# A change to a kernel

A Trainium2 kernel in raw Bass. Each change is traced through the code before it is run; then its result is given, and at the end why.

## The inputs

From the reference program:

~~~python
kernel_name = 'mk_gnn_preln_d1_gnn_r8_7db78e'
~~~

The reference program's inputs, by name, type and shape:

~~~text
x: float32 [6250, 64]
src: int32 [200000]
dst: int32 [200000]
edge_attr_64: float32 [200000, 64]
L0_gnn_Wq: float32 [3, 64, 64]
L0_gnn_bq: float32 [3, 64]
L0_gnn_Wk: float32 [3, 64, 64]
L0_gnn_bk: float32 [3, 64]
L0_gnn_Wv: float32 [3, 64, 64]
L0_gnn_bv: float32 [3, 64]
L0_gnn_We: float32 [3, 64, 64]
L0_gnn_Ws: float32 [3, 64, 64]
L0_gnn_bs: float32 [3, 64]
L0_gnn_ln_gamma: float32 [2, 64]
L0_gnn_ln_beta: float32 [2, 64]
~~~

## The kernel

This version passes the check below. Parts that the changes do not touch are left out, as marked.

~~~python
from contextlib import ExitStack
import numpy as np
import concourse.bass as bass
from concourse import mybir
F32 = mybir.dt.float32
I32 = mybir.dt.int32
ALU = mybir.AluOpType
ACT = mybir.ActivationFunctionType
AX = mybir.AxisListType.X
N, E, D, LAYERS = 6250, 200000, 64, 3
P = 128
EPS = 1e-5
BLOCKS = -(-N // P)
# ... lines 14 to 25 stand in the diff
NG = 7
GROUPS = BLOCKS // NG
# ... lines 28 to 35 stand in the diff
            return ctx.enter_context(nc.sbuf_tensor(name, shape, dt))
        def sem(name):
            return ctx.enter_context(nc.semaphore(name))
        iota_i = sb("iota_i", [P, STEPS], I32)
        iota_row = sb("iota_row", [P, STEPS])
# ... lines 41 to 103 stand in the diff
        work = sb("work", [P, BLOCKS, D])
        stat = sb("stat", [P, BLOCKS])
        spread = sb("spread", [P, BLOCKS])
        deviation = sb("deviation", [P, BLOCKS])
        inverse = sb("inverse", [P, BLOCKS])
# ... lines 109 to 116 stand in the diff
        wk_sb = sb("wk_sb", [D, ZW])
        wv_sb = sb("wv_sb", [2 * D, D])
        ws_sb = sb("ws_sb", [HW, D])
        wqk = sb("wqk", [D + 1, ZW])
        gamma_sb = sb("gamma_sb", [P, D])
        beta_sb = sb("beta_sb", [P, D])
        bank = [ctx.enter_context(nc.psum_tensor(f"bank{i}", [P, 512], F32)) for i in range(8)]
        dst_row, alpha_row = bank[0], bank[1]
# ... lines 125 to 168 stand in the diff
                sp.dma_start(wk_sb[:, :], w_keys[bass.ds(l, 1), :, :].rearrange("o a b -> (o a) b")).then_inc(weights_in, 16)
            def load_out_weights(l):
                sp.dma_start(wv_sb[:, :], w_values[bass.ds(l, 1), :, :].rearrange("o a b -> (o a) b")).then_inc(s_w, 16)
                sp.dma_start(ws_sb[:, :], w_skip[bass.ds(l, 1), :, :].rearrange("o a b -> (o a) b")).then_inc(s_w, 16)
            def load_norm(l):
                sp.dma_start(gamma_sb[:, :], gamma[bass.ds(l, 1), :].partition_broadcast(P)).then_inc(s_norm, 16)
                sp.dma_start(beta_sb[:, :], beta[bass.ds(l, 1), :].partition_broadcast(P)).then_inc(s_norm, 16)
            def store_h(l):
                sp.wait_ge(h_ready, l + 1)
                sp.dma_start(node_view(h_table), hx[:, :, 0:D]).then_inc(h_stored, 16)
                sp.wait_ge(qq_ready, (l + 1) * GROUPS)
# ... lines 180 to 215 stand in the diff
                load_out_weights(l)
                load_norm(l)
                sp.wait_ge(wqk_ready, l + 1)
                sp.sem_inc(passed_sp, 1)
                load_weights(l + 1)
                edge_phase(l)
# ... lines 222 to 224 left out
            sp.wait_ge(out_ready, 1)
            whole = N // P
            sp.dma_start(out[0:whole * P, :].rearrange("(b p) d -> p b d", p=P), work[:, 0:whole, :]).then_inc(s_out, 16)
            sp.dma_start(out[whole * P:N, :], work[0:N - whole * P, whole, :]).then_inc(s_out, 16)
            sp.wait_ge(s_out, 32)
        @block.gpsimd
# ... lines 231 to 253 stand in the diff
            return t.rearrange("p (o d) -> p o d", o=1).broadcast_to([P, BLOCKS, t.shape[1]])
        @block.vector
        def _(dve):
            V = nc.vector
            def chain(name, base=0):
                n = [0]
                def step(instruction):
                    n[0] += 1
# ... lines 262 to 337 stand in the diff
                did(V.tensor_scalar(spread[:, :], stat[:, :], 1.0 / D, None, ALU.mult))
                did(V.tensor_tensor(work[:, :, :], src, spread_over(spread[:, :], D), ALU.subtract))
                did(V.tensor_tensor(new[:, :, :], work[:, :, :], work[:, :, :], ALU.mult))
                did(V.tensor_reduce(stat[:, :], new[:, :, :], AX, ALU.add))
                V.tensor_scalar(spread[:, :], stat[:, :], 1.0 / D, EPS, ALU.mult, ALU.add).then_inc(variance_ready, 1)
                dve.wait_ge(deviation_ready, n + 1)
# ... lines 344 to 353 left out
                return finish
            def keep_qq(n):
                with dve.Fori(0, GROUPS) as g:
                    dve.wait_ge(qq_done, n * GROUPS + g + 1)
                    for k, i in enumerate(range(0, NG, 3)):
                        m = min(3, NG - i)
# ... lines 360 to 384 stand in the diff
                dve.wait_ge(barred_ready, g + 1)
                dve.wait_ge(alpha_row_ready, g + 1)
                dve.sem_inc(passed_dve, 1)
                V.tensor_tensor_reduce(masked[:, u % 2, :], alpha_row[:, 0:C], barred[:, u % 2, :], 1.0, LOW, ALU.add, ALU.max,
                                       max_step[:, u:u + 1]).then_inc(max_step_ready, 1)
                dve.wait_ge(less_before_ready, g + 1)
# ... lines 391 to 430 stand in the diff
                V.reciprocal(inverse[:, :], stat[:, :]).then_inc(weights_ready, 1)
                dve.wait_ge(weights_ready, l + 1)
                dve.sem_inc(passed_dve, 1)
                with dve.Fori(0, GROUPS) as g:
                    V.tensor_tensor(mean_g[:, :, :], u_all[:, bass.ds(g * NG, NG), 0:2 * D],
                                    spread_over(inverse[:, bass.ds(g * NG, NG)], 2 * D), ALU.mult).then_inc(mean_ready, 1)
# ... lines 437 to 452 left out
            did = chain(last_dve)
# ... lines 454 to 462 left out
        def _(act):
            A = nc.scalar
            def barred_of(g, u):
                act.wait_ge(at_node_ready, g + 1)
                A.activation(barred[:, u % 2, :], at_node[:, u % 2, :], ACT.Copy, bias=LOW, scale=-LOW)\
                    .then_inc(barred_ready, 1)
            def step(g, u, ahead=True):
                act.wait_ge(less_now_ready, g + 2)
                A.activation(prob_row[:, u % 2, :], masked[:, u % 2, :], ACT.Exp, bias=less_now[:, u:u + 1])\
                    .then_inc(prob_row_ready, 1)
# ... lines 473 to 490 stand in the diff
                A.activation(wqk[:, :], bank[7][0:D + 1, 0:ZW], ACT.Copy, scale=float(D) ** -0.5).then_inc(wqk_ready, 1)
                with act.Fori(0, GROUPS) as g:
                    A.activation(hx_g[:, :, 0:D + 1], hx[:, bass.ds(g * NG, NG), 0:D + 1], ACT.Copy).then_inc(hx_g_ready, 1)
                    act.wait_ge(qt_done, n * GROUPS + g + 1)
                    A.activation(ht[0:D + 1, 0:4, :], bank[0][0:D + 1, :].rearrange("p (i n) -> p i n", n=P), ACT.Copy)
                    A.activation(ht[0:D + 1, 4:NG, :], bank[1][0:D + 1, 0:(NG - 4) * P].rearrange("p (i n) -> p i n", n=P),
# ... lines 497 to 519 left out
            outputs(LAYERS - 1)
            act.wait_ge(shifted_ready, 1)
            A.activation(exps[:, :, :], work[:, :, :], ACT.Exp).then_inc(exp_ready, 1)
            act.wait_ge(sum_ready, 1)
            A.activation(deviation[:, :], spread[:, :], ACT.Ln).then_inc(log_ready, 1)
# ... lines 525 to 595 stand in the diff
                pe.wait_ge(wqk_ready, n + 1)
                pe.sem_inc(passed_pe, 1)
                with pe.Fori(0, GROUPS) as g:
                    pe.wait_ge(hx_g_ready, n * GROUPS + g + 1)
                    for i in range(NG):
                        last = T.transpose(bank[i // 4][0:D + 1, (i % 4) * P:(i % 4 + 1) * P],
# ... lines 602 to 604 left out
                    for i in range(NG):
                        last = product(bank[2 + i // 3][:, (i % 3) * ZW:(i % 3 + 1) * ZW], ht[0:D + 1, i, :], wqk[:, :])
                    last.then_inc(qq_done, 1)
                    pe.wait_ge(qq_ready, n * GROUPS + g + 1)
            def outputs(l):
                pe.wait_ge(s_w, (l + 1) * 32)
                pe.sem_inc(passed_pe, 1)
                with pe.Fori(0, GROUPS) as g:
                    pe.wait_ge(mean_ready, l * GROUPS + g + 1)
                    for i in range(NG):
                        last = T.transpose(bank[i // 4][:, (i % 4) * P:(i % 4 + 1) * P],
# ... lines 616 to 618 left out
                    for i in range(NG):
                        last = T.transpose(bank[2 + i // 4][0:HW, (i % 4) * P:(i % 4 + 1) * P],
# ... lines 621 to 624 left out
                    for i in range(NG):
                        product(bank[4][:, i * D:(i + 1) * D], zt[:, i, :], wv_sb[:, :], True, False)
                        last = product(bank[4][:, i * D:(i + 1) * D], ht[:, i, :], ws_sb[:, :], False, True)
# ... lines 628 to 636 left out
def kernel(x, src, dst, edge_attr_64, L0_gnn_Wq, L0_gnn_bq, L0_gnn_Wk, L0_gnn_bk, L0_gnn_Wv, L0_gnn_bv, L0_gnn_We,
# ... lines 638 to 641 left out
    src, dst, edge_attr = np.asarray(src), np.asarray(dst), np.asarray(edge_attr_64)
    wq, wk, wv, we, ws = map(np.asarray, (L0_gnn_Wq, L0_gnn_Wk, L0_gnn_Wv, L0_gnn_We, L0_gnn_Ws))
    bq, bk, bv, bs = (np.asarray(b)[:, None, :] for b in (L0_gnn_bq, L0_gnn_bk, L0_gnn_bv, L0_gnn_bs))
    def turned(a):
        return a.transpose(0, 2, 1)
    dst_padded = np.concatenate([dst, np.full(EPAD - E, FAR, dst.dtype)])
# ... lines 648 to 655 stand in the diff
        "w_values": np.concatenate([wv, we], axis=1),
        "w_skip": np.concatenate([ws, bs, bv], axis=1),
        "gamma": np.asarray(L0_gnn_ln_gamma),
        "beta": np.asarray(L0_gnn_ln_beta),
    }
# ... lines 661 to 665 left out
~~~

## The check

Each version is built for the chip and then run in the instruction-level simulator with its race detector on. The run must end, and the outputs must be finite and agree with the reference within bounds. A version can fail by a data race, a semaphore race, a deadlock, NaN or inf, wrong values, a read of memory that it has not written, or a refusal by the build. The simulator fills memory that was never written with NaN and refuses most reads of bytes that still belong to an earlier tile. The race detector takes semaphore waits and drains, with what follows from them, as order. Queue order serves between TensorE's matmuls and transposes, except in the row-tile case below; on another engine it does not order a compute instruction's write after an earlier compute instruction's read, whatever the distance. It also counts as data races, when nothing orders them, two engines on one PSUM bank and 32-partition quadrant, reads included; two matmuls from different row tiles of one tiling mode into one bank and quadrant; and two Pool instructions in which different Q7 cores both read or both write the same 16 partitions, the cores being counted from each operand's start partition. A wait on an engine's compute instruction covers its earlier compute instructions. Most reads of SBUF or PSUM bytes last written under another tensor's name are refused, padding included.

## Change 1, to the kernel above

~~~diff
--- before.py
+++ after.py
@@ -14,12 +14,17 @@
 NPAD = BLOCKS * P
 TILES = 4
 C = TILES * P
-LOG_C = C.bit_length() - 1
-SLOTS = 4
-STEPS = -(-(E // C + BLOCKS) // SLOTS) * SLOTS
-ROUNDS = STEPS // SLOTS
-SAMPLE = 32
-EPAD = P * BLOCKS * SAMPLE
+CHUNKS = 392
+SLOTS = 8
+ROUNDS = CHUNKS // SLOTS
+EPAD = CHUNKS * C
+ROWS = EPAD // P
+ROW_BLOCKS = -(-ROWS // P)
+CHUNK_BLOCKS = -(-CHUNKS // P)
+ROW_GROUPS = -(-ROW_BLOCKS // 4)
+STEPS = CHUNKS + BLOCKS - 1
+BODY = 4
+LATE = 4
 FAR = 1 << 20
 ZW = 2 * D + 1
 HW = D + 2
@@ -28,8 +33,8 @@
 LOW = -1e30
 NORM_OPS, MEAN_OPS = 7, 1
 LOWER = -1e35
-assert EPAD >= E + C and GROUPS * NG == BLOCKS
-def program(nc, x, ends, dst_rows, edge_attr, wq_t, w_keys, w_values, w_skip, gamma, beta, out):
+assert EPAD >= E and CHUNKS % SLOTS == 0 and STEPS % BODY == 0 and GROUPS * NG == BLOCKS
+def program(nc, x, src_rows, dst_rows, dst_last, edge_attr, wq_t, w_keys, w_values, w_skip, gamma, beta, out):
     h_table = nc.dram_tensor("h_table", (NPAD, D), F32).ap()
     with ExitStack() as ctx:
         def sb(name, shape, dt=F32):
@@ -41,63 +46,36 @@
         iota_pi = sb("iota_pi", [P, 1], I32)
         iota_p = sb("iota_p", [P, 1])
         ident = sb("ident", [P, P])
-        ones = sb("ones", [P, 1])
-        dst_all = sb("dst_all", [P, BLOCKS * SAMPLE], I32)
-        below = sb("below", [P, BLOCKS + 1, BLOCKS])
-        limits = sb("limits", [P, BLOCKS + 1])
-        limit_p = sb("limit_p", [P, 1])
-        coarse = sb("coarse", [P, BLOCKS + 1])
-        row_f = sb("row_f", [P, 1])
-        row_i = sb("row_i", [P, 1], I32)
-        window = sb("window", [P, SAMPLE], I32)
-        fine = sb("fine", [P, SAMPLE])
-        fine_n = sb("fine_n", [P, 1])
-        start_col = sb("start_col", [P, 1])
-        shift_a = sb("shift_a", [P, P])
-        shift_b = sb("shift_b", [P, P])
-        next_less = sb("next_less", [P, P])
-        less_prev = sb("less_prev", [P, P])
-        earlier = sb("earlier", [P, P])
-        n_edges = sb("n_edges", [P, 1])
-        end_col = sb("end_col", [P, 1])
-        end_step = sb("end_step", [P, 1])
-        n_i = sb("n_i", [P, 1], I32)
-        n_shifted = sb("n_shifted", [P, 1], I32)
-        n_steps = sb("n_steps", [P, 1])
-        first_step = sb("first_step", [P, 1])
-        base = sb("base", [P, 1])
-        base_step = sb("base_step", [P, 1])
-        begun = sb("begun", [P, STEPS])
-        left_f = sb("left_f", [1, STEPS])
-        left_i = sb("left_i", [1, STEPS], I32)
-        left_t = sb("left_t", [1, STEPS], I32)
-        left_n = sb("left_n", [1, STEPS])
-        step_tiles = sb("step_tiles", [1, STEPS], I32)
-        is_later = sb("is_later", [P, P])
-        at_f = sb("at_f", [1, STEPS])
-        at_c = sb("at_c", [1, STEPS])
-        step_edge = sb("step_edge", [1, STEPS], I32)
-        step_block = sb("step_block", [1, STEPS], I32)
+        rows_f = sb("rows_f", [P, 2, ROW_BLOCKS, P])
+        dst_f = sb("dst_f", [P, ROW_BLOCKS * P])
+        src_i = sb("src_i", [P, ROW_BLOCKS * P], I32)
+        last_i = sb("last_i", [P, CHUNK_BLOCKS], I32)
+        last_b = sb("last_b", [P, CHUNK_BLOCKS], I32)
+        last_f = sb("last_f", [P, CHUNK_BLOCKS])
+        chunk_i = sb("chunk_i", [P, CHUNK_BLOCKS], I32)
+        chunk_f = sb("chunk_f", [P, CHUNK_BLOCKS])
+        steps_to = sb("steps_to", [P, CHUNK_BLOCKS])
+        ones_pp = sb("ones_pp", [P, P])
+        at_chunk = sb("at_chunk", [P, STEPS])
+        step_chunk = sb("step_chunk", [1, STEPS], I32)
+        chunk_steps = sb("chunk_steps", [1, CHUNK_BLOCKS * P], I32)
         node_0 = sb("node_0", [P, STEPS])
         same = sb("same", [P, STEPS])
         cap = sb("cap", [P, STEPS])
-        pair = sb("pair", [P, SLOTS, TILES * 2], I32)
+        index = sb("index", [P, SLOTS, TILES], I32)
         z = sb("z", [P, SLOTS, TILES, ZW])
-        instead = sb("instead", [1, SLOTS * TILES], I32)
-        qq = sb("qq", [P, SLOTS, ZW])
-        rel = sb("rel", [P, SLOTS, TILES])
-        alpha = sb("alpha", [P, SLOTS, TILES])
+        rel = sb("rel", [P, BODY, TILES])
+        alpha = sb("alpha", [P, BODY, TILES])
         at_node = sb("at_node", [P, 2, C])
         barred = sb("barred", [P, 2, C])
         masked = sb("masked", [P, 2, C])
         prob_row = sb("prob_row", [P, 2, C])
         weigh = sb("weigh", [P, 2, TILES, P])
         scratch_z = sb("scratch_z", [P, TILES, ZW])
-        less_before = sb("less_before", [P, SLOTS])
-        max_step = sb("max_step", [P, SLOTS])
-        less_now = sb("less_now", [P, SLOTS])
-        rescale = sb("rescale", [P, SLOTS])
-        total = sb("total", [P, SLOTS, ZW])
+        less_before = sb("less_before", [P, BODY])
+        max_step = sb("max_step", [P, BODY])
+        less_now = sb("less_now", [P, BODY])
+        rescale = sb("rescale", [P, BODY])
         x_in = sb("x_in", [P, BLOCKS, D])
         hx = sb("hx", [P, BLOCKS, HW])
         new = sb("new", [P, BLOCKS, D])
@@ -109,8 +87,11 @@
         u_all = sb("u_all", [P, BLOCKS, ZW])
         mean_g = sb("mean_g", [P, NG, 2 * D])
         hx_g = sb("hx_g", [P, NG, HW])
-        exps = sb("exps", [P, BLOCKS, D])
+        exps = u_all[:, :, 0:D]
         qq_all = sb("qq_all", [P, BLOCKS, ZW])
+        rows_i = qq_all[:, :, :].rearrange("p b d -> p (b d)")[:, 0:2 * ROW_BLOCKS * P].bitcast(I32)\
+            .rearrange("p (k b e) -> p k b e", k=2, e=P)
+        over = work[:, :, :].rearrange("p b d -> p (b d)")[:, 0:CHUNK_BLOCKS * STEPS].rearrange("p (k s) -> p k s", s=STEPS)
         zt = sb("zt", [P, NG, P])
         ht = sb("ht", [HW, NG, P])
         wq_sb = sb("wq_sb", [D, D + 1])
@@ -125,44 +106,51 @@
         q_edge = [bank[2], bank[3]]
         sums = bank[4]
         weigh_t = bank[5]
-        s_x, s_dst, s_w, s_norm, weights_in = map(sem, (
-            "s_x", "s_dst", "s_w", "s_norm", "weights_in"))
-        s_iota, prep_dve, prep_dve2, coarse_ready, pe_prep = map(sem, (
-            "s_iota", "prep_dve", "prep_dve2", "coarse_ready", "pe_prep"))
-        row_ready, s_window, start_ready, n_steps_ready, base_ready = map(sem, (
-            "row_ready", "s_window", "start_ready", "n_steps_ready", "base_ready"))
-        begun_ready, base_step_ready, s_table, rel_ready, dst_row_ready = map(sem, (
-            "begun_ready", "base_step_ready", "s_table", "rel_ready", "dst_row_ready"))
-        at_node_ready, barred_ready, q_edge_ready, alpha_ready, alpha_row_ready = map(sem, (
-            "at_node_ready", "barred_ready", "q_edge_ready", "alpha_ready", "alpha_row_ready"))
-        max_step_ready, less_before_ready, less_now_ready, prob_row_ready, weigh_t_ready = map(sem, (
-            "max_step_ready", "less_before_ready", "less_now_ready", "prob_row_ready", "weigh_t_ready"))
-        tiles_ready, end_ready, end_step_ready, rescale_ready, weigh_ready = map(sem, (
-            "tiles_ready", "end_ready", "end_step_ready", "rescale_ready", "weigh_ready"))
-        sums_ready, total_ready, total_kept, norm_dve, variance_ready = map(sem, (
-            "sums_ready", "total_ready", "total_kept", "norm_dve", "variance_ready"))
-        deviation_ready, h_ready, h_stored, wqk_done, wqk_ready = map(sem, (
-            "deviation_ready", "h_ready", "h_stored", "wqk_done", "wqk_ready"))
-        qt_done, qt_ready, qq_done, qq_ready, mean_dve = map(sem, (
-            "qt_done", "qt_ready", "qq_done", "qq_ready", "mean_dve"))
-        mean_ready, weights_ready, hx_g_ready, hx_h_ready, zt_done = map(sem, (
-            "mean_ready", "weights_ready", "hx_g_ready", "hx_h_ready", "zt_done"))
-        zt_ready, ht_done, ht_ready, new_done, new_ready = map(sem, (
-            "zt_ready", "ht_done", "ht_ready", "new_done", "new_ready"))
-        last_dve, shifted_ready, exp_ready, sum_ready, log_ready = map(sem, (
-            "last_dve", "shifted_ready", "exp_ready", "sum_ready", "log_ready"))
-        out_ready, s_out = map(sem, (
-            "out_ready", "s_out"))
-        pair_loaded = [sem(f"pair_loaded{u}") for u in range(SLOTS)]
+        s_x, s_rows, s_last, rows_ready, rows_turned = map(sem, (
+            "s_x", "s_rows", "s_last", "rows_ready", "rows_turned"))
+        rows_kept, over_ready, steps_turned, table_dve, index_ready = map(sem, (
+            "rows_kept", "over_ready", "steps_turned", "table_dve", "index_ready"))
+        slot_free, chunk_ready, s_w, s_norm, weights_in = map(sem, (
+            "slot_free", "chunk_ready", "s_w", "s_norm", "weights_in"))
+        s_iota, prep_dve, pe_prep, s_table, rel_ready = map(sem, (
+            "s_iota", "prep_dve", "pe_prep", "s_table", "rel_ready"))
+        dst_row_ready, at_node_ready, barred_ready, q_edge_ready, alpha_ready = map(sem, (
+            "dst_row_ready", "at_node_ready", "barred_ready", "q_edge_ready", "alpha_ready"))
+        alpha_row_ready, max_step_ready, less_before_ready, less_now_ready, prob_row_ready = map(sem, (
+            "alpha_row_ready", "max_step_ready", "less_before_ready", "less_now_ready", "prob_row_ready"))
+        weigh_t_ready, rescale_ready, weigh_ready, sums_ready, total_ready = map(sem, (
+            "weigh_t_ready", "rescale_ready", "weigh_ready", "sums_ready", "total_ready"))
+        norm_dve, variance_ready, deviation_ready, h_ready, h_stored = map(sem, (
+            "norm_dve", "variance_ready", "deviation_ready", "h_ready", "h_stored"))
+        wqk_done, wqk_ready, qt_done, qt_ready, qq_done = map(sem, (
+            "wqk_done", "wqk_ready", "qt_done", "qt_ready", "qq_done"))
+        qq_ready, mean_dve, mean_ready, weights_ready, hx_g_ready = map(sem, (
+            "qq_ready", "mean_dve", "mean_ready", "weights_ready", "hx_g_ready"))
+        hx_h_ready, zt_done, zt_ready, ht_done, ht_ready = map(sem, (
+            "hx_h_ready", "zt_done", "zt_ready", "ht_done", "ht_ready"))
+        new_done, new_ready, last_dve, shifted_ready, exp_ready = map(sem, (
+            "new_done", "new_ready", "last_dve", "shifted_ready", "exp_ready"))
+        sum_ready, log_ready, out_ready, s_out = map(sem, (
+            "sum_ready", "log_ready", "out_ready", "s_out"))
         edge_loaded = [sem(f"edge_loaded{u}") for u in range(SLOTS)]
         h_loaded = [sem(f"h_loaded{u}") for u in range(SLOTS)]
         passed_sp, passed_pool, passed_dve, passed_pe = map(sem, ("passed_sp", "passed_pool", "passed_dve", "passed_pe"))
         block = ctx.enter_context(nc.Block())
+        def block_of(s, c):
+            return (s - c).with_bounds(min_val=0, max_val=BLOCKS - 1)
         def node_view(t):
             return t.rearrange("(b p) d -> p b d", p=P)
         @block.sync
         def _(sp):
-            sp.dma_start(dst_all[:, :], dst_rows.rearrange("(p k) c -> p (k c)", p=P)).then_inc(s_dst, 16)
+            whole = ROWS // P
+            for k, rows in enumerate((dst_rows, src_rows)):
+                sp.dma_start(rows_i[:, k, 0:whole, :], rows[0:whole * P, :].rearrange("(b p) e -> p b e", p=P)).then_inc(s_rows, 16)
+                sp.dma_start(rows_i[0:ROWS - whole * P, k, whole, :], rows[whole * P:ROWS, :]).then_inc(s_rows, 16)
+            whole = CHUNKS // P
+            sp.wait_ge(s_last, 1)
+            sp.dma_start(last_i[:, 0:whole], dst_last[0:whole * P, :].rearrange("(k p) o -> p (k o)", p=P),
+                         allow_slow_non_contiguous=True).then_inc(s_last, 16)
+            sp.dma_start(last_i[0:CHUNKS - whole * P, whole:whole + 1], dst_last[whole * P:CHUNKS, :]).then_inc(s_last, 16)
             sp.dma_start(x_in[:, :, :], node_view(x)).then_inc(s_x, 16)
             def load_weights(l):
                 sp.dma_start(wq_sb[:, :], wq_t[bass.ds(l, 1), :, :].rearrange("o a b -> (o a) b")).then_inc(weights_in, 16)
@@ -180,36 +168,31 @@
                 sp.sem_inc(passed_sp, 1)
                 sp.wait_ge(h_stored, (l + 1) * 16)
                 sp.sem_inc(passed_sp, 1)
-            def load_step(s, u):
-                at = sp.value_load(step_edge[0:1, bass.ds(s, 1)], min_val=0, max_val=E)
-                b = sp.value_load(step_block[0:1, bass.ds(s, 1)], min_val=0, max_val=BLOCKS - 1)
-                sp.dma_start(pair[:, u, :].rearrange("p (k o) -> p k o", o=2), ends[bass.ds(at, C), :].rearrange("(k p) o -> p k o", p=P))\
-                    .then_inc(pair_loaded[u], 16)
-                sp.dma_start(z[:, u, :, D:2 * D], edge_attr[bass.ds(at, C), :].rearrange("(k p) d -> p k d", p=P))\
+            def load_chunk(l, c, u):
+                sp.sem_inc(slot_free, 1)
+                sp.dma_start(z[:, u, :, D:2 * D], edge_attr[bass.ds(c * C, C), :].rearrange("(k p) d -> p k d", p=P))\
                     .then_inc(edge_loaded[u], 16)
-                sp.dma_start(qq[:, u, :], qq_all[:, bass.ds(b, 1), :].rearrange("p o d -> p (o d)"))\
-                    .then_inc(edge_loaded[u], 16)
-            def keep_total(l, s, u):
-                b = sp.value_load(step_block[0:1, bass.ds(s, 1)], min_val=0, max_val=BLOCKS - 1)
-                sp.wait_ge(total_ready, l * STEPS + s + 2)
-                sp.wait_ge(total_kept, (l * STEPS + s + SLOTS) * 16)
-                sp.dma_start(u_all[:, bass.ds(b, 1), :].rearrange("p o d -> p (o d)"), total[:, u, :])\
-                    .then_inc(total_kept, 16)
+            def tell_chunk(n, u):
+                sp.wait_ge(edge_loaded[u], n * 16)
+                sp.sem_inc(passed_sp, 1)
+                sp.wait_ge(h_loaded[u], n * 16 * TILES)
+                sp.sem_inc(chunk_ready, 1)
             def edge_phase(l):
                 for u in range(SLOTS):
-                    load_step(u, u)
+                    load_chunk(l, u, u)
+                for u in range(SLOTS - LATE):
+                    tell_chunk(l * ROUNDS + 1, u)
                 with sp.Fori(0, ROUNDS - 1) as r:
                     for u in range(SLOTS):
-                        s = r * SLOTS + u
-                        keep_total(l, s, u)
-                        load_step(s + SLOTS, u)
-                for u in range(SLOTS):
-                    s = STEPS - SLOTS + u
-                    keep_total(l, s, u)
+                        c = r * SLOTS + u
+                        steps = sp.value_load(chunk_steps[0:1, bass.ds(c, 1)], min_val=1, max_val=STEPS)
+                        sp.wait_ge(sums_ready, l * STEPS + steps)
+                        load_chunk(l, c + SLOTS, u)
+                        late = u + SLOTS - LATE
+                        tell_chunk(l * ROUNDS + r + 1 + late // SLOTS, late % SLOTS)
+                for u in range(SLOTS - LATE, SLOTS):
+                    tell_chunk((l + 1) * ROUNDS, u)
             load_weights(0)
-            sp.wait_ge(total_ready, 1)
-            for u in range(SLOTS):
-                sp.dma_start(u_all[:, u, :], total[:, u, :]).then_inc(total_kept, 16)
             sp.wait_ge(s_table, 1)
             store_h(0)
             with sp.Fori(0, LAYERS - 1) as l:
@@ -231,23 +214,26 @@
         def _(pool):
             pool.iota(iota_i[:, :], [[1, STEPS]], base=0, channel_multiplier=0).then_inc(s_iota, 1)
             pool.iota(iota_pi[:, :], [[0, 1]], base=0, channel_multiplier=1).then_inc(s_iota, 1)
-            pool.wait_ge(row_ready, 1)
-            pool.indirect_dma_start(window[0:BLOCKS + 1, :], None, dst_rows[:, :],
-                                    bass.IndirectOffsetOnAxis(ap=row_i[0:BLOCKS + 1, 0:1], axis=0)).then_inc(s_window, 16)
-            pool.wait_ge(tiles_ready, 1)
-            with pool.Fori(0, LAYERS) as l, pool.Fori(0, ROUNDS) as r:
-                for u in range(SLOTS):
-                    pool.wait_ge(pair_loaded[u], (l * ROUNDS + r + 1) * 16)
-                    pool.sem_inc(passed_pool, 1)
-                    tiles = pool.value_load(step_tiles[0:1, bass.ds(r * SLOTS + u, 1)], min_val=0, max_val=TILES)
-                    for j in range(TILES):
-                        with pool.If(tiles > j):
+            pool.iota(chunk_i[:, :], [[P, CHUNK_BLOCKS]], base=0, channel_multiplier=1).then_inc(s_iota, 1)
+            pool.wait_ge(rows_kept, 2 * ROW_GROUPS)
+            def index_of(c, u):
+                pool.tensor_copy(index[:, u, :], src_i[:, bass.ds(c * TILES, TILES)]).then_inc(index_ready, 1)
+            with pool.Fori(0, LAYERS) as l:
+                index_of(0, 0)
+                with pool.Fori(0, ROUNDS) as r:
+                    for u in range(SLOTS):
+                        c = r * SLOTS + u
+                        pool.wait_ge(index_ready, l * (CHUNKS + 1) + c + 1)
+                        pool.wait_ge(slot_free, l * CHUNKS + c + 1)
+                        pool.sem_inc(passed_pool, 1)
+                        for j in range(TILES):
                             pool.indirect_dma_start(z[:, u, j, 0:D], None, h_table[:, :],
-                                                    bass.IndirectOffsetOnAxis(ap=pair[:, u, 2 * j:2 * j + 1], axis=0))\
+                                                    bass.IndirectOffsetOnAxis(ap=index[:, u, j:j + 1], axis=0))\
                                 .then_inc(h_loaded[u], 16)
-                        with pool.Else():
-                            pool.dma_start(instead[0:1, u * TILES + j:u * TILES + j + 1], pair[0:1, u, 0:1])\
-                                .then_inc(h_loaded[u], 16)
+                            if j == 0:
+                                index_of(c + 1, (u + 1) % SLOTS)
+                pool.wait_ge(index_ready, (l + 1) * (CHUNKS + 1))
+                pool.sem_inc(passed_pool, 1)
         def spread_over(t, n):
             return t.rearrange("p (b o) -> p b o", o=1).broadcast_to([t.shape[0], t.shape[1], n])
         def per_block(t):
@@ -262,76 +248,46 @@
                     instruction.then_inc(name, 1)
                     dve.wait_ge(name, base + n[0])
                 return step
-            B1 = BLOCKS + 1
             did = chain(prep_dve)
-            V.memset(z[:, :, :, :], 1.0)
+            V.memset(last_i[:, :], FAR).then_inc(s_last, 1)
+            V.memset(z[:, :, :, 2 * D:ZW], 1.0)
             V.memset(hx[:, :, D:HW], 1.0)
-            V.memset(total[:, :, :], 0.0).then_inc(total_ready, 1)
+            V.memset(u_all[:, :, :], 0.0).then_inc(total_ready, 1)
             V.memset(less_now[:, :], -LOW).then_inc(less_now_ready, 1)
-            V.memset(ones[:, :], 1.0)
-            dve.wait_ge(s_iota, 2)
+            V.memset(ones_pp[:, :], 1.0)
+            dve.wait_ge(s_iota, 3)
             V.tensor_copy(iota_row[:, :], iota_i[:, :])
+            V.tensor_copy(chunk_f[:, :], chunk_i[:, :])
             did(V.tensor_copy(iota_p[:, :], iota_pi[:, :]))
-            V.tensor_scalar(limits[:, :], iota_row[:, 0:B1], float(P), None, ALU.mult)
-            V.tensor_scalar(limit_p[:, :], iota_p[:, :], float(P), None, ALU.mult)
-            V.tensor_scalar(shift_a[:, :], iota_row[:, 0:P], 1.0, None, ALU.add)
-            V.tensor_scalar(shift_b[:, :], iota_row[:, 0:P], -1.0, None, ALU.add)
-            V.tensor_scalar(earlier[:, :], iota_row[:, 0:P], iota_p[:, 0:1], None, ALU.is_gt)
-            did(V.tensor_scalar(ident[:, :], iota_row[:, 0:P], iota_p[:, 0:1], None, ALU.is_equal))
-            V.tensor_scalar(next_less[:, :], shift_a[:, :], iota_p[:, 0:1], None, ALU.is_equal)
-            V.tensor_scalar(less_prev[:, :], shift_b[:, :], iota_p[:, 0:1], None, ALU.is_equal)
-            did(V.tensor_scalar(is_later[:, :], iota_p[:, 0:1].broadcast_to([P, P]), 0.0, float(P), ALU.is_gt, ALU.mult))
-            V.tensor_tensor(next_less[:, :], next_less[:, :], ident[:, :], ALU.subtract)
-            V.tensor_tensor(less_prev[:, :], ident[:, :], less_prev[:, :], ALU.subtract)
-            dve.wait_ge(s_dst, 16)
-            samples = dst_all[:, :].rearrange("p (m c) -> p c m", c=SAMPLE)[:, 0:1, :]
-            did(V.tensor_tensor(below[:, :, :], samples.broadcast_to([P, B1, BLOCKS]),
-                                spread_over(limits[:, :], BLOCKS), ALU.is_lt))
-            V.tensor_reduce(coarse[:, :], below[:, :, :], AX, ALU.add).then_inc(coarse_ready, 1)
-            dve.wait_ge(pe_prep, 1)
-            did(V.tensor_scalar(row_f[0:B1, :], bank[0][0:B1, 0:1], -1.0, 0.0, ALU.add, ALU.max))
-            V.tensor_copy(row_i[0:B1, :], row_f[0:B1, :]).then_inc(row_ready, 1)
-            dve.wait_ge(s_window, 16)
-            did(V.tensor_scalar(fine[0:B1, :], window[0:B1, :], limit_p[0:B1, 0:1], None, ALU.is_lt))
-            did(V.tensor_reduce(fine_n[0:B1, :], fine[0:B1, :], AX, ALU.add))
-            V.scalar_tensor_tensor(start_col[0:B1, :], row_f[0:B1, :], float(SAMPLE), fine_n[0:B1, :],
-                                   ALU.mult, ALU.add).then_inc(start_ready, 1)
-            dve.wait_ge(pe_prep, 2)
-            did(V.tensor_scalar(n_edges[0:BLOCKS, :], bank[1][0:BLOCKS, 0:1], float(C - 1), None, ALU.add))
-            did(V.tensor_copy(n_i[0:BLOCKS, :], n_edges[0:BLOCKS, :]))
-            did(V.tensor_scalar(n_shifted[0:BLOCKS, :], n_i[0:BLOCKS, :], LOG_C, None, ALU.arith_shift_right))
-            V.tensor_scalar(n_steps[0:BLOCKS, :], n_shifted[0:BLOCKS, :], 1.0, None, ALU.max).then_inc(n_steps_ready, 1)
-            dve.wait_ge(pe_prep, 3)
-            did(V.tensor_copy(first_step[0:BLOCKS, :], bank[2][0:BLOCKS, 0:1]))
-            V.scalar_tensor_tensor(base[0:BLOCKS, :], first_step[0:BLOCKS, :], -float(C), start_col[0:BLOCKS, :],
-                                   ALU.mult, ALU.add).then_inc(base_ready, 1)
-            V.tensor_tensor(end_col[0:BLOCKS, :], n_edges[0:BLOCKS, :], start_col[0:BLOCKS, :], ALU.add).then_inc(end_ready, 1)
-            V.tensor_scalar(begun[0:BLOCKS, :], iota_row[0:BLOCKS, :], first_step[0:BLOCKS, 0:1], None,
-                            ALU.is_ge).then_inc(begun_ready, 1)
-            dve.wait_ge(pe_prep, 4)
-            V.tensor_copy(base_step[0:BLOCKS, :], bank[3][0:BLOCKS, 0:1]).then_inc(base_step_ready, 1)
-            V.tensor_scalar(at_c[:, :], iota_row[0:1, :], float(C), None, ALU.mult).then_inc(prep_dve2, 1)
-            dve.wait_ge(pe_prep, 5)
-            V.tensor_copy(end_step[0:BLOCKS, :], bank[6][0:BLOCKS, 0:1]).then_inc(end_step_ready, 1)
-            dve.wait_ge(pe_prep, 6)
-            dve.wait_ge(prep_dve2, 1)
-            did(V.tensor_tensor(at_f[:, :], bank[4][0:1, 0:STEPS], at_c[:, :], ALU.add))
-            did(V.tensor_scalar(at_c[:, :], at_f[:, :], float(E), None, ALU.min))
-            V.tensor_copy(step_edge[:, :], at_c[:, :])
-            dve.wait_ge(pe_prep, 7)
-            did(V.tensor_copy(node_0[:, :], bank[5][:, 0:STEPS]))
-            did(V.tensor_scalar(at_f[:, :], node_0[0:1, :], 1.0 / P, None, ALU.mult))
-            V.tensor_copy(step_block[:, :], at_f[:, :]).then_inc(s_table, 1)
+            V.tensor_scalar(ident[:, :], iota_row[:, 0:P], iota_p[:, 0:1], None, ALU.is_equal)
+            whole = ROWS // P
+            dve.wait_ge(s_rows, 64)
+            V.memset(rows_f[:, :, whole, :], 0.0).then_inc(table_dve, 1)
+            V.tensor_copy(rows_f[:, :, 0:whole, :], rows_i[:, :, 0:whole, :])
+            dve.wait_ge(table_dve, 1)
+            V.tensor_copy(rows_f[0:ROWS - whole * P, :, whole, :], rows_i[0:ROWS - whole * P, :, whole, :]).then_inc(rows_ready, 1)
+            dve.wait_ge(s_last, 33)
+            did(V.tensor_scalar(last_b[:, :], last_i[:, :], P.bit_length() - 1, None, ALU.arith_shift_right))
+            did(V.tensor_scalar(last_f[:, :], last_b[:, :], float(BLOCKS - 1), 1.0, ALU.min, ALU.add))
+            did(V.tensor_tensor(steps_to[:, :], last_f[:, :], chunk_f[:, :], ALU.add))
+            for k in range(CHUNK_BLOCKS):
+                last = V.tensor_scalar(over[:, k, :], iota_row[:, :], steps_to[:, k:k + 1], None, ALU.is_ge)
+            last.then_inc(over_ready, 1)
+            dve.wait_ge(steps_turned, 1)
+            did(V.tensor_copy(at_chunk[:, :], bank[7][:, 0:STEPS]))
+            V.tensor_copy(step_chunk[:, :], at_chunk[0:1, :])
+            V.tensor_copy(chunk_steps[:, :], bank[6][0:1, 0:CHUNK_BLOCKS * P]).then_inc(s_table, 1)
+            did(V.tensor_tensor(same[:, :], iota_row[:, :], at_chunk[:, :], ALU.subtract))
+            did(V.tensor_scalar(node_0[:, :], same[:, :], float(P), None, ALU.mult))
             did(V.tensor_tensor(same[:, 1:STEPS], node_0[:, 1:STEPS], node_0[:, 0:STEPS - 1], ALU.is_equal))
             V.memset(cap[:, 0:1], -LOWER)
             did(V.tensor_scalar(cap[:, 1:STEPS], same[:, 1:STEPS], 2 * LOWER, -LOWER, ALU.mult, ALU.add))
-            dve.wait_ge(pe_prep, 8)
-            did(V.tensor_tensor(left_f[:, :], bank[6][0:1, 0:STEPS], at_c[:, :], ALU.subtract))
-            did(V.tensor_scalar(left_n[:, :], left_f[:, :], float(P - C), None, ALU.add))
-            did(V.tensor_copy(left_i[:, :], left_n[:, :]))
-            did(V.tensor_scalar(left_t[:, :], left_i[:, :], P.bit_length() - 1, None, ALU.arith_shift_right))
-            did(V.tensor_scalar(left_f[:, :], left_t[:, :], 0.0, float(TILES), ALU.max, ALU.min))
-            V.tensor_copy(step_tiles[:, :], left_f[:, :]).then_inc(tiles_ready, 1)
+            for k, kept in enumerate((dst_f, src_i)):
+                for b in range(ROW_GROUPS):
+                    m = min(4, ROW_BLOCKS - 4 * b) * P
+                    dve.wait_ge(rows_turned, k * ROW_GROUPS + b + 1)
+                    V.tensor_copy(kept[:, 4 * b * P:4 * b * P + m], bank[b % 4][:, 0:m]).then_inc(rows_kept, 1)
+            dve.wait_ge(rows_kept, 2 * ROW_GROUPS)
             def norm(n, norms_done, src, finish):
                 did = chain(norm_dve, norms_done)
                 did(V.tensor_reduce(stat[:, :], src, AX, ALU.add))
@@ -360,25 +316,27 @@
                         last = V.tensor_copy(qq_all[:, bass.ds(g * NG + i, m), :],
                                              bank[2 + k][:, 0:m * ZW].rearrange("p (i d) -> p i d", i=m))
                     last.then_inc(qq_ready, 1)
-            def rel_of(l, r, s, u):
-                dve.wait_ge(pair_loaded[u], (l * ROUNDS + r + 1) * 16)
-                dst = pair[:, u, :].rearrange("p (j c) -> p j c", c=2)[:, :, 1]
-                V.tensor_scalar(rel[:, u, :], dst, node_0[:, bass.ds(s, 1)], None, ALU.subtract).then_inc(rel_ready, 1)
+            def chunk_of(s):
+                return dve.value_load(step_chunk[0:1, bass.ds(s, 1)], min_val=0, max_val=CHUNKS - 1)
+            def rel_of(s, u, c):
+                V.tensor_scalar(rel[:, u, :], dst_f[:, bass.ds(c * TILES, TILES)], node_0[:, bass.ds(s, 1)], None,
+                                ALU.subtract).then_inc(rel_ready, 1)
             def at_node_of(l, s, u):
                 dve.wait_ge(dst_row_ready, l * STEPS + s + 1)
                 V.tensor_scalar(at_node[:, u % 2, :], dst_row[:, 0:C], iota_p[:, 0:1], None, ALU.is_equal)\
                     .then_inc(at_node_ready, 1)
-            def alpha_of(l, r, s, u):
-                dve.wait_ge(edge_loaded[u], (l * ROUNDS + r + 1) * 32)
-                dve.wait_ge(h_loaded[u], (l * ROUNDS + r + 1) * 16 * TILES)
+            def alpha_of(l, s, u, c):
+                dve.wait_ge(chunk_ready, l * CHUNKS + c + 1)
+                slot = c % SLOTS
                 for j in range(TILES):
                     if j % 2 == 0:
                         dve.wait_ge(q_edge_ready, (l * STEPS + s) * TILES + j + 2)
-                    last = V.tensor_tensor_reduce(scratch_z[:, j, :], q_edge[j // 2][:, (j % 2) * 256:(j % 2) * 256 + ZW], z[:, u, j, :],
-                                                  1.0, 0.0, ALU.mult, ALU.add, alpha[:, u, j:j + 1])
+                    last = V.scalar_tensor_tensor(scratch_z[:, j, :], q_edge[j // 2][:, (j % 2) * 256:(j % 2) * 256 + ZW], 1.0,
+                                                  z[:, bass.ds(slot, 1), j, :].rearrange("p o d -> p (o d)"),
+                                                  ALU.mult, ALU.mult, accum_out=alpha[:, u, j:j + 1])
                 last.then_inc(alpha_ready, 1)
             def maximum_of(l, s, u):
-                g, before = l * STEPS + s, (u - 1) % SLOTS
+                g, before = l * STEPS + s, (u - 1) % BODY
                 dve.wait_ge(less_now_ready, g + 1)
                 V.tensor_scalar(less_before[:, u:u + 1], less_now[:, before:before + 1], cap[:, bass.ds(s, 1)], None, ALU.max)\
                     .then_inc(less_before_ready, 1)
@@ -391,40 +349,45 @@
                 dve.wait_ge(max_step_ready, g + 1)
                 V.scalar_tensor_tensor(less_now[:, u:u + 1], max_step[:, u:u + 1], -1.0, less_before[:, u:u + 1],
                                        ALU.mult, ALU.min).then_inc(less_now_ready, 1)
-            def total_of(l, s, u):
+            def total_of(l, s, u, c):
                 g = l * STEPS + s
-                dve.wait_ge(total_kept, (g + 1) * 16)
+                b = block_of(s, c)
+                block_sums = u_all[:, bass.ds(b, 1), :].rearrange("p o d -> p (o d)")
                 dve.wait_ge(rescale_ready, g + 1)
                 dve.wait_ge(total_ready, g + 1)
                 dve.wait_ge(sums_ready, g + 1)
-                V.scalar_tensor_tensor(total[:, u, :], total[:, (u - 1) % SLOTS, :], rescale[:, u:u + 1], sums[:, 0:ZW],
+                dve.sem_inc(passed_dve, 1)
+                V.scalar_tensor_tensor(block_sums, block_sums, rescale[:, u:u + 1], sums[:, 0:ZW],
                                        ALU.mult, ALU.add).then_inc(total_ready, 1)
-            def step(l, r, s, u, rel2=True, ahead=True, total1=True):
-                v, w = (u + 1) % SLOTS, (u + 2) % SLOTS
+            def step(l, s, u, chunk, rel2=True, ahead=True, total1=True):
                 if rel2:
-                    rel_of(l, r + (u + 2) // SLOTS, s + 2, w)
+                    rel_of(s + 2, (u + 2) % BODY, chunk[2])
                 maximum_of(l, s, u)
                 if ahead:
-                    at_node_of(l, s + 1, v)
+                    at_node_of(l, s + 1, (u + 1) % BODY)
                 if total1:
-                    total_of(l, s - 1, (u - 1) % SLOTS)
+                    total_of(l, s - 1, (u - 1) % BODY, chunk[-1])
                 if ahead:
-                    alpha_of(l, r + (u + 1) // SLOTS, s + 1, v)
+                    alpha_of(l, s + 1, (u + 1) % BODY, chunk[1])
             def edge_phase(l):
-                rel_of(l, 0, 0, 0)
-                rel_of(l, 0, 1, 1)
+                chunk = {i: chunk_of(i) for i in (0, 1, 2)}
+                rel_of(0, 0, chunk[0])
+                rel_of(1, 1, chunk[1])
                 at_node_of(l, 0, 0)
-                alpha_of(l, 0, 0, 0)
-                step(l, 0, 0, 0, total1=False)
-                with dve.Fori(0, ROUNDS - 1) as r:
-                    for i in range(1, SLOTS + 1):
-                        step(l, r + i // SLOTS, r * SLOTS + i, i % SLOTS)
-                for u in range(1, SLOTS):
-                    step(l, ROUNDS - 1, STEPS - SLOTS + u, u, rel2=u < SLOTS - 2, ahead=u < SLOTS - 1)
-                total_of(l, STEPS - 1, SLOTS - 1)
+                alpha_of(l, 0, 0, chunk[0])
+                step(l, 0, 0, chunk, total1=False)
+                with dve.Fori(0, STEPS // BODY - 1) as r:
+                    for i in range(1, BODY + 1):
+                        s = r * BODY + i
+                        step(l, s, i % BODY, {i: chunk_of(s + i) for i in (-1, 1, 2)})
+                for u in range(1, BODY):
+                    s = STEPS - BODY + u
+                    near = {i: chunk_of(s + i) for i in (-1, 1, 2) if s + i < STEPS}
+                    step(l, s, u, near, rel2=u < BODY - 2, ahead=u < BODY - 1)
+                total_of(l, STEPS - 1, BODY - 1, chunk_of(STEPS - 1))
             def outputs(l):
                 did = chain(mean_dve, l * MEAN_OPS)
-                dve.wait_ge(total_kept, ((l + 1) * STEPS + SLOTS) * 16)
+                dve.wait_ge(total_ready, (l + 1) * STEPS + 1)
                 weight = u_all[:, :, 2 * D:ZW].rearrange("p b o -> p (b o)")
                 V.tensor_scalar(hx[:, :, D + 1:HW].rearrange("p b o -> p (b o)"), weight, 0.0, None, ALU.is_gt)
                 did(V.tensor_scalar(stat[:, :], weight, 1e-30, None, ALU.max))
@@ -473,18 +436,18 @@
                 A.activation(rescale[:, u:u + 1], less_before[:, u:u + 1], ACT.Exp, bias=less_now[:, u:u + 1], scale=-1.0)\
                     .then_inc(rescale_ready, 1)
                 if ahead:
-                    barred_of(g + 1, (u + 1) % SLOTS)
+                    barred_of(g + 1, (u + 1) % BODY)
                 act.wait_ge(weigh_t_ready, g + 1)
                 A.activation(weigh[:, u % 2, :, :], weigh_t[:, 0:C].rearrange("p (j n) -> p j n", n=P), ACT.Copy)\
                     .then_inc(weigh_ready, 1)
             def edge_phase(l):
                 barred_of(l * STEPS, 0)
                 step(l * STEPS, 0)
-                with act.Fori(0, ROUNDS - 1) as r:
-                    for i in range(1, SLOTS + 1):
-                        step(l * STEPS + r * SLOTS + i, i % SLOTS)
-                for u in range(1, SLOTS):
-                    step(l * STEPS + STEPS - SLOTS + u, u, u < SLOTS - 1)
+                with act.Fori(0, STEPS // BODY - 1) as r:
+                    for i in range(1, BODY + 1):
+                        step(l * STEPS + r * BODY + i, i % BODY)
+                for u in range(1, BODY):
+                    step(l * STEPS + STEPS - BODY + u, u, u < BODY - 1)
             def make_qq(n):
                 act.wait_ge(h_ready, n + 1)
                 act.wait_ge(wqk_done, n + 1)
@@ -525,71 +488,77 @@
         @block.tensor
         def _(pe):
             T = nc.tensor
-            B1 = BLOCKS + 1
             def product(out, left, right, start=True, stop=True):
                 return T.matmul(out, left, right, start=start, stop=stop)
-            pe.wait_ge(coarse_ready, 1)
-            product(bank[0][0:B1, 0:1], coarse[:, :], ones[:, :]).then_inc(pe_prep, 1)
-            pe.wait_ge(start_ready, 1)
-            product(bank[1][0:BLOCKS, 0:1], next_less[0:B1, 0:BLOCKS], start_col[0:B1, :]).then_inc(pe_prep, 1)
-            pe.wait_ge(n_steps_ready, 1)
-            product(bank[2][0:BLOCKS, 0:1], earlier[0:BLOCKS, 0:BLOCKS], n_steps[0:BLOCKS, :]).then_inc(pe_prep, 1)
-            pe.wait_ge(base_ready, 1)
-            product(bank[3][0:BLOCKS, 0:1], less_prev[0:BLOCKS, 0:BLOCKS], base[0:BLOCKS, :]).then_inc(pe_prep, 1)
-            pe.wait_ge(end_ready, 1)
-            product(bank[6][0:BLOCKS, 0:1], less_prev[0:BLOCKS, 0:BLOCKS], end_col[0:BLOCKS, :]).then_inc(pe_prep, 1)
-            pe.wait_ge(base_step_ready, 1)
-            pe.wait_ge(begun_ready, 1)
-            product(bank[4][0:1, 0:STEPS], base_step[0:BLOCKS, :], begun[0:BLOCKS, :]).then_inc(pe_prep, 1)
-            product(bank[5][:, 0:STEPS], is_later[0:BLOCKS, :], begun[0:BLOCKS, :]).then_inc(pe_prep, 1)
-            pe.wait_ge(end_step_ready, 1)
-            product(bank[6][0:1, 0:STEPS], end_step[0:BLOCKS, :], begun[0:BLOCKS, :]).then_inc(pe_prep, 1)
+            pe.wait_ge(over_ready, 1)
+            for k in range(CHUNK_BLOCKS):
+                product(bank[6][0:1, k * P:(k + 1) * P], steps_to[:, k:k + 1], ident[:, :])
+            for k in range(CHUNK_BLOCKS):
+                last = product(bank[7][:, 0:STEPS], ones_pp[:, :], over[:, k, :], k == 0, k == CHUNK_BLOCKS - 1)
+            last.then_inc(steps_turned, 1)
+            for k in range(2):
+                for b in range(ROW_GROUPS):
+                    if k:
+                        pe.wait_ge(rows_kept, b + 1)
+                    for i in range(4 * b, min(4 * b + 4, ROW_BLOCKS)):
+                        last = T.transpose(bank[b % 4][:, (i % 4) * P:(i % 4 + 1) * P], rows_f[:, k, i, :], ident[:, :])
+                    last.then_inc(rows_turned, 1)
+            pe.wait_ge(rows_kept, 2 * ROW_GROUPS)
+            def chunk_of(s):
+                return pe.value_load(step_chunk[0:1, bass.ds(s, 1)], min_val=0, max_val=CHUNKS - 1)
             def dst_row_of(g, u):
                 pe.wait_ge(rel_ready, g + 1)
                 for j in range(TILES):
                     last = T.transpose(dst_row[:, j * P:(j + 1) * P], rel[:, u, j:j + 1].broadcast_to([P, P]), ident[:, :])
                 last.then_inc(dst_row_ready, 1)
-            def q_edge_of(l, r, g, u):
+            def q_edge_of(g, u, b):
                 pe.wait_ge(at_node_ready, g + 1)
-                pe.wait_ge(edge_loaded[u], (l * ROUNDS + r + 1) * 32)
+                pe.sem_inc(passed_pe, 1)
                 for j in range(TILES):
-                    product(q_edge[j // 2][:, (j % 2) * 256:(j % 2) * 256 + ZW],
-                            at_node[:, u % 2, j * P:(j + 1) * P], qq[:, u, :]).then_inc(q_edge_ready, 1)
+                    product(q_edge[j // 2][:, (j % 2) * 256:(j % 2) * 256 + ZW], at_node[:, u % 2, j * P:(j + 1) * P],
+                            qq_all[:, bass.ds(b, 1), :].rearrange("p o d -> p (o d)")).then_inc(q_edge_ready, 1)
             def alpha_row_of(g, u):
                 pe.wait_ge(alpha_ready, g + 1)
                 for j in range(TILES):
                     last = T.transpose(alpha_row[:, j * P:(j + 1) * P], alpha[:, u, j:j + 1].broadcast_to([P, P]), ident[:, :])
                 last.then_inc(alpha_row_ready, 1)
-            def sums_of(g, u):
+            def sums_of(g, u, c):
                 pe.wait_ge(weigh_ready, g + 1)
+                slot = c % SLOTS
                 for j in range(TILES):
-                    last = product(sums[:, 0:ZW], weigh[:, u % 2, j, :], z[:, u, j, :], j == 0, j == TILES - 1)
+                    last = product(sums[:, 0:ZW], weigh[:, u % 2, j, :],
+                                   z[:, bass.ds(slot, 1), j, :].rearrange("p o d -> p (o d)"), j == 0, j == TILES - 1)
                 last.then_inc(sums_ready, 1)
-            def step(l, r, s, u, dst_row2=True, ahead=True, sums1=True):
+            def step(l, s, u, chunk, dst_row2=True, ahead=True, sums1=True):
                 g = l * STEPS + s
                 alpha_row_of(g, u)
                 if sums1:
-                    sums_of(g - 1, (u - 1) % SLOTS)
+                    sums_of(g - 1, (u - 1) % BODY, chunk[-1])
                 if ahead:
-                    q_edge_of(l, r + (u + 1) // SLOTS, g + 1, (u + 1) % SLOTS)
+                    q_edge_of(g + 1, (u + 1) % BODY, block_of(s + 1, chunk[1]))
                 pe.wait_ge(prob_row_ready, g + 1)
                 for j in range(TILES):
                     last = T.transpose(weigh_t[:, j * P:(j + 1) * P], prob_row[:, u % 2, j * P:(j + 1) * P], ident[:, :])
                 last.then_inc(weigh_t_ready, 1)
                 if dst_row2:
-                    dst_row_of(g + 2, (u + 2) % SLOTS)
+                    dst_row_of(g + 2, (u + 2) % BODY)
             def edge_phase(l):
+                chunk = {i: chunk_of(i) for i in (0, 1)}
                 dst_row_of(l * STEPS, 0)
-                q_edge_of(l, 0, l * STEPS, 0)
+                q_edge_of(l * STEPS, 0, 0)
                 dst_row_of(l * STEPS + 1, 1)
-                step(l, 0, 0, 0, sums1=False)
-                with pe.Fori(0, ROUNDS - 1) as r:
-                    for i in range(1, SLOTS + 1):
-                        step(l, r + i // SLOTS, r * SLOTS + i, i % SLOTS)
-                for u in range(1, SLOTS):
-                    step(l, ROUNDS - 1, STEPS - SLOTS + u, u, dst_row2=u < SLOTS - 2, ahead=u < SLOTS - 1)
+                step(l, 0, 0, chunk, sums1=False)
+                with pe.Fori(0, STEPS // BODY - 1) as r:
+                    for i in range(1, BODY + 1):
+                        s = r * BODY + i
+                        step(l, s, i % BODY, {i: chunk_of(s + i) for i in (-1, 1)})
+                for u in range(1, BODY):
+                    s = STEPS - BODY + u
+                    step(l, s, u, {i: chunk_of(s + i) for i in (-1, 1) if s + i < STEPS}, dst_row2=u < BODY - 2, ahead=u < BODY - 1)
+                chunk = chunk_of(STEPS - 1)
                 pe.wait_ge(total_ready, (l + 1) * STEPS)
-                sums_of(l * STEPS + STEPS - 1, SLOTS - 1)
+                pe.sem_inc(passed_pe, 1)
+                sums_of(l * STEPS + STEPS - 1, BODY - 1, chunk)
             def make_qq(n):
                 pe.wait_ge(weights_in, (n + 1) * 32)
                 product(bank[7][0:D + 1, 0:ZW], wq_sb[:, :], wk_sb[:, :]).then_inc(wqk_done, 1)
@@ -648,8 +617,9 @@
     src_padded = np.concatenate([src, np.zeros(EPAD - E, src.dtype)])
     laid = {
         "x": np.concatenate([np.asarray(x), np.zeros((NPAD - N, D), np.float32)]),
-        "ends": np.stack([src_padded, dst_padded], axis=1),
-        "dst_rows": dst_padded.reshape(-1, SAMPLE),
+        "src_rows": src_padded.reshape(ROWS, P),
+        "dst_rows": dst_padded.reshape(ROWS, P),
+        "dst_last": dst_padded[C - 1::C, None],
         "edge_attr": np.concatenate([edge_attr, np.zeros((EPAD - E, D), np.float32)]),
         "wq_t": np.concatenate([turned(wq), turned(bq)], axis=2),
         "w_keys": np.concatenate([turned(wk), turned(we), turned(bk)], axis=2),
~~~

### Trace

1. Hunks in order.
 - Constants: CHUNKS=392, SLOTS=8, ROUNDS=49, EPAD=200704, ROWS=1568, ROW_BLOCKS=13, CHUNK_BLOCKS=4, ROW_GROUPS=4, STEPS=440, BODY=4, LATE=4.
 - Buffers: old tables go. `rows_f`, `dst_f`, `src_i`, `last_*`, `steps_to`, `step_chunk`, `chunk_steps` and `index` come; `z` has 8 slots. `exps` views `u_all`, `rows_i` views `qq_all`, `over` views `work`.
 - Semaphores: `pair_loaded` and `total_kept` go; `slot_free`, `chunk_ready`, `index_ready`, `rows_*` and `s_last` come.
 - SP: table loads, `load_chunk`, `tell_chunk`. Pool: index copies, unconditional gathers.
 - DVE: new tables, `chunk_of`, `accum_out`, totals in `u_all`. ACT: BODY indices. PE: table products on banks 6 and 7, transposes on banks 0-3, dynamic operands. Host: new layouts.

2. Sizes. 440 % 4 = 0 and 392 % 8 = 0, so the assert holds. `rows_i` takes 3328 of `qq_all`'s 6321 columns; `over` takes 1760 of `work`'s 3136. Added: `rows_f` 13312, `dst_f` and `src_i` 13312, larger `z` +8256. Removed: nine [1,STEPS] rows 15840, of which two return, `exps` 12544, `below` 9800, `dst_all` 6272, `shift` and mask tables about 3 KB, `qq` and `total` 4128. The balance is downward, so space is no concern.

3. Does the step table cover each chunk and block pair? `steps_to` = c + min(dst_last>>7, 48) + 1. The chunk at step s is the number of c with `steps_to` <= s. Chunk c therefore runs from c+last[c-1] to c+last[c], and b = s-c runs from last[c-1] to last[c]. Chunk 390 ends in FAR, giving 390+49=439; chunk 391 gives 440. Step 439 sees chunks 0..390 finished, so chunk 391, block 48. Entries 392..511 hold FAR and exceed 440, so they never count. In range throughout.

4. `last_i`: DVE memset gives `s_last` 1; SP waits 1, then loads columns 0:3 and [0:8,3:4], reaching 33. The wait for 1 can be met only by the memset, since both DMAs follow it; 33 needs all three. The Trainium skill's DMA page advises a dedicated semaphore that is 0 at first DMA use, and this one is 1. That advice concerns counting, and the two waits remain unambiguous; a small doubt remains over the builder.

5. Row layout. `rows_i` gets 12 full blocks and 32 rows of the thirteenth. DVE clears `rows_f[:, :, 12, :]`, waits `table_dve`, and copies the 32 rows. Reads touch written bytes only. Transposed, `dst_f[e,row]` = dst[row*128+e]; chunk c takes columns 4c..4c+3, the same order as "(k p) d -> p k d" for `z`. The last index copy, c=392, reads columns 1568..1571 of 1664, which the zero rows filled.

6. PE table work. `over_ready` is a later DVE instruction than `ident`, `ones_pp`, `steps_to` and `rows_f`, so one wait covers all. Bank 7 accumulates four products with start only at k=0; bank 6 has four single products on disjoint columns, nothing accumulating. For k=1 the transposes wait `rows_kept >= b+1`, so DVE has left bank b. Both PE and DVE then wait for 8, before `step_chunk` is loaded as a value and before banks are reused. SP waits `s_table` for `chunk_steps`. `over` may be overwritten by the norm: `steps_turned` follows its readers.

7. SP counts. The prologue loads 8, the loop 48*8=384: 392 `slot_free` increments per layer. Tells: 4, then 384, then 4. At r=0,u=0, `late`=4 tells chunk 4; at u=4, `late`=8 tells slot 0 with count 2, chunk 8; at r=47,u=7, slot 3, chunk 387. Order is by chunk, matching DVE's `chunk_ready >= l*CHUNKS+c+1`.

8. Can SP block the pipeline? In iteration c it waits for the sums of chunk c's last step; PE issues these after `alpha_row_of` the next step, which may need chunk c+1. Chunks through c+3 are already told. Each tell needs gathers for c+4, whose slot is already free. No cycle.

9. Reuse of `z`. SP waits `sums_ready` through `steps_to[c]` before loading c+8. Sums of a step follow its alpha, so DVE and PE reads both precede the write. The ones column 2D:ZW is set once and neither transfer touches it. Across layers, `store_h` waits `h_ready`, after all sums.

10. Reuse of `index`. `index_of(c + 1, (u + 1) % SLOTS)` overwrites the slot gathered for chunk c-7. Is that gather finished? In the steady state `slot_free` for c was raised after tells 0..c-5, so yes. At c=7 in each layer, the prologue raises all eight `slot_free` before any tell: `index_of(8, 0)` follows no completion wait for chunk 0's gathers.

11. What still orders that pair: the wait for `index_ready` at c=7 is met by the copy issued after chunk 6's first gather, so all Pool work of chunk 0 precedes it. The Trainium skill says Q7 cores compute SWDGE descriptors in software, so the indices are consumed on Pool while descriptors are built, not by the data transfer. Under that account the wait covers the reads. A detector that charges the index read to the whole DMA would report a race here; this is the main doubt.

12. Totals. `block_sums` is read and written in place, with `sums` as the only PSUM input. `total_ready >= g+1` orders successive totals. A new block has cap 1e35, so rescale is 0 and the old finite value, zero in layer 0, is dropped. A new chunk in the same block keeps `same`=1 and accumulates. `outputs` waits (l+1)*440+1, the full count.

13. Bank 4: DVE's total of g-2 precedes alpha of g, which PE awaits before the sums of g-1; the tail waits `total_ready`. Banks 2 and 3: `alpha_row_of(g)` precedes `q_edge_of(g+1)`. `qq_all` is read by PE after `qq_ready`. Tail dictionaries: u=1 has s=437 and chunk[2] at 439; u=3 needs only chunk[-1]. All keys exist.

14. `alpha_of` takes one PSUM and one SBUF input, legal for VectorE; `accum_out` has to sum the products for the logits to be right. ACT's `exps` write into `u_all` follows `shifted_ready`, after every mean was read.

15. Weighing: counts, layouts and bank uses close. The riskiest access is the `index` rewrite at c=7, closed by `pool.wait_ge(index_ready, l * (CHUNKS + 1) + c + 1)` if index reads belong to Pool; otherwise a data race. A pass is the likelier forecast.

Verdict before the run: it passes the check (chance of passing: 64 in 100).

### Result

The version failed with a data race.

~~~text
RaceCondition: Single-core race (core 0)
WRITE(index) without proper synchronization with prior op READ(index) that updates h_loaded0 to 16, but this WRITE only waited on h_loaded0 >= 0.
Prior Instruction I-824 :  PL DMACopy out=[dt.float32@z_set:[[4128, 128], [1, 64]]] in=[dt.float32@h_table_set:[[64, 6272], [1, 64]], dt.int32@index_set:[[32, 128], [1, 1]], R[Pool_last_index_822]] queue=qPoolDynamic mode=Copy oob_is_err=True cce_op=AluOpType.bypass single_packet=False ant_dge_precooked=False  update:S[h_loaded0]+=16
Current Instruction I-1049 :  PL TensorCopy out=[dt.int32@index_set:[[32, 128], [1, 4]]] in=[dt.int32@src_i_set:R[Pool_tmp_1056][[1664, 128], [1, 4]]]  update:S[index_ready]++1
~~~

## Trying a fix

Step 10 found it, and step 11 excused it: I-1049 is `index_of(8, 0)`, I-824 chunk 0's first gather, whose read of `index` ends only with `h_loaded0`. Pool must wait for 64 counts there, all four gathers; the indexed wait keeps every slot's rewrite behind its own gathers.

~~~diff
--- before.py
+++ after.py
@@ -226,4 +226,5 @@
                         pool.wait_ge(index_ready, l * (CHUNKS + 1) + c + 1)
                         pool.wait_ge(slot_free, l * CHUNKS + c + 1)
+                        pool.wait_ge(h_loaded[(u + 1) % SLOTS], (l * ROUNDS + r + (u + 1) // SLOTS) * 16 * TILES)
                         pool.sem_inc(passed_pool, 1)
                         for j in range(TILES):
~~~

For u below 7 the wait counts the slot's r finished rounds of the layer; for u=7 it adds the gathers of chunk 8r, already issued. Each round brings 64 counts, and the slot's next gathers follow the wait on Pool, so neither a deadlock nor a semaphore race should arise. It also covers `index_of(0, 0)` of the next layer. The remaining risk is a second fault behind this early stop, in the dynamic slots or totals. Chance of passing: 77 in 100.

The patched version passed the check.

The run confirms that a wait on chunk 0's gathers closes the race; it is no chip run. The patch cures the fault the checker defines. Only c=7 lacked that order, so the other slots' waits repeat what `slot_free` brings. Standing before the `j` loop, the wait also holds chunk 7's own gathers until chunk 0's have ended. "Pool must wait" is too strong: SP could have waited before the eighth `slot_free`.

## Why change 1 failed

The rule comes from the message: a gather's read of its offsets stays open until a wait or an explicit drain that covers that gather's completion reaches the writer. Before the change SP refilled `pair` only after `total_ready`, which lies behind DVE's wait for `h_loaded`. Harm on a chip is unclear: by the Trainium skill's DMA page, Q7 cores generate SWDGE descriptors in software, which leaves open here whether a later copy could reach the offsets first.

The trace in hindsight. Step 11 went wrong by closing step 10's gap with `pool.wait_ge(index_ready, l * (CHUNKS + 1) + c + 1)`. It took the offset read to end once Pool has built the descriptors, an inference from who builds them. The order that the DMA page gives between a DMA and later work is its completion semaphore.

The printed code showed the gap. The gather's only signal is `.then_inc(h_loaded[u], 16)`, and `index_ready` is the signal of a different instruction, the copy. Step 10's own count had every steady copy covered by `h_loaded` through `slot_free`, with c=7 the exception in each layer. Step 11 named the reading under which the detector would object, yet step 15 still weighed toward a pass. Of the deciding steps, 7 and 10 hold.

To carry over. When a buffer of gather offsets is rotated, check for each rewrite, the prologue's first wrap included, that a wait or an explicit drain that covers the earlier gather's completion reaches the writer, directly or through another engine.
